# DLRM tower: finer-grained table loading and splitting for the one-hot lookups, an earlier switch of the last lookup feature, and a narrower stationary operand in the dot stage

A Trainium2 kernel in raw Bass, reviewed for correctness before it was run.

## The reference

~~~python
import numpy as np
import jax
import jax.numpy as jnp
def _softmax(x, axis=-1):
    return jax.nn.softmax(x, axis=axis)
def _gelu(x):
    return jax.nn.gelu(x, approximate=True)
def _silu(x):
    return jax.nn.silu(x)
def _sigmoid(x):
    return jax.nn.sigmoid(x)
def _layernorm(x, axis=-1, eps=1e-05):
    m = jnp.mean(x, axis=axis, keepdims=True)
    v = jnp.var(x, axis=axis, keepdims=True)
    return (x - m) / jnp.sqrt(v + eps)
def _scatter_add(tgt, idx, src, axis=0):
    return tgt.at[idx].add(src)
def _segment_sum(src, seg, n):
    return jax.ops.segment_sum(src, seg, n)
kernel_name = 'mk_dlrm_tower_d1_rec_r8_e823e0'
def setup_inputs(seed: int=0):
    np.random.seed(seed)
    _w = jnp.asarray
    def _rec_inputs():
        import jax
        import jax.numpy as jnp
        _tk = jax.random.key(seed)
        ids = jnp.stack([jax.random.randint(jax.random.fold_in(_tk, 200 + f), (512,), 0, v, jnp.int32) for f, v in enumerate([12500, 1250, 125000, 1000, 12500, 1250, 1250, 1000, 12500, 1000, 1250, 12500, 1250, 1250, 1000, 1000, 1250, 12500, 1250, 1250, 12500, 12500, 1000, 1000, 1250, 1250])], axis=1)
        tbl_0 = 0.05 * jax.random.normal(jax.random.fold_in(_tk, 500 + 0), (12500, 128), jnp.float32)
        tbl_1 = 0.05 * jax.random.normal(jax.random.fold_in(_tk, 500 + 1), (1250, 128), jnp.float32)
        tbl_2 = 0.05 * jax.random.normal(jax.random.fold_in(_tk, 500 + 2), (125000, 128), jnp.float32)
        tbl_3 = 0.05 * jax.random.normal(jax.random.fold_in(_tk, 500 + 3), (1000, 128), jnp.float32)
        tbl_4 = 0.05 * jax.random.normal(jax.random.fold_in(_tk, 500 + 4), (12500, 128), jnp.float32)
        tbl_5 = 0.05 * jax.random.normal(jax.random.fold_in(_tk, 500 + 5), (1250, 128), jnp.float32)
        tbl_6 = 0.05 * jax.random.normal(jax.random.fold_in(_tk, 500 + 6), (1250, 128), jnp.float32)
        tbl_7 = 0.05 * jax.random.normal(jax.random.fold_in(_tk, 500 + 7), (1000, 128), jnp.float32)
        tbl_8 = 0.05 * jax.random.normal(jax.random.fold_in(_tk, 500 + 8), (12500, 128), jnp.float32)
        tbl_9 = 0.05 * jax.random.normal(jax.random.fold_in(_tk, 500 + 9), (1000, 128), jnp.float32)
        tbl_10 = 0.05 * jax.random.normal(jax.random.fold_in(_tk, 500 + 10), (1250, 128), jnp.float32)
        tbl_11 = 0.05 * jax.random.normal(jax.random.fold_in(_tk, 500 + 11), (12500, 128), jnp.float32)
        tbl_12 = 0.05 * jax.random.normal(jax.random.fold_in(_tk, 500 + 12), (1250, 128), jnp.float32)
        tbl_13 = 0.05 * jax.random.normal(jax.random.fold_in(_tk, 500 + 13), (1250, 128), jnp.float32)
        tbl_14 = 0.05 * jax.random.normal(jax.random.fold_in(_tk, 500 + 14), (1000, 128), jnp.float32)
        tbl_15 = 0.05 * jax.random.normal(jax.random.fold_in(_tk, 500 + 15), (1000, 128), jnp.float32)
        tbl_16 = 0.05 * jax.random.normal(jax.random.fold_in(_tk, 500 + 16), (1250, 128), jnp.float32)
        tbl_17 = 0.05 * jax.random.normal(jax.random.fold_in(_tk, 500 + 17), (12500, 128), jnp.float32)
        tbl_18 = 0.05 * jax.random.normal(jax.random.fold_in(_tk, 500 + 18), (1250, 128), jnp.float32)
        tbl_19 = 0.05 * jax.random.normal(jax.random.fold_in(_tk, 500 + 19), (1250, 128), jnp.float32)
        tbl_20 = 0.05 * jax.random.normal(jax.random.fold_in(_tk, 500 + 20), (12500, 128), jnp.float32)
        tbl_21 = 0.05 * jax.random.normal(jax.random.fold_in(_tk, 500 + 21), (12500, 128), jnp.float32)
        tbl_22 = 0.05 * jax.random.normal(jax.random.fold_in(_tk, 500 + 22), (1000, 128), jnp.float32)
        tbl_23 = 0.05 * jax.random.normal(jax.random.fold_in(_tk, 500 + 23), (1000, 128), jnp.float32)
        tbl_24 = 0.05 * jax.random.normal(jax.random.fold_in(_tk, 500 + 24), (1250, 128), jnp.float32)
        tbl_25 = 0.05 * jax.random.normal(jax.random.fold_in(_tk, 500 + 25), (1250, 128), jnp.float32)
        _rk = jax.random.fold_in(_tk, 7)
        r_dense_features = -0.000520686 + 1.00062 * jax.random.normal(jax.random.fold_in(_rk, 101), (512, 128), jnp.float32)
        W_top1 = 0.0405887 * jax.random.normal(jax.random.fold_in(_tk, 801), (607, 512), jnp.float32)
        W_top2 = 0.0441942 * jax.random.normal(jax.random.fold_in(_tk, 802), (512, 256), jnp.float32)
        W_top3 = 0.0625 * jax.random.normal(jax.random.fold_in(_tk, 803), (256, 1), jnp.float32)
        b_top1 = jnp.zeros((512,), jnp.float32)
        b_top2 = jnp.zeros((256,), jnp.float32)
        return (r_dense_features, ids, tbl_0, tbl_1, tbl_2, tbl_3, tbl_4, tbl_5, tbl_6, tbl_7, tbl_8, tbl_9, tbl_10, tbl_11, tbl_12, tbl_13, tbl_14, tbl_15, tbl_16, tbl_17, tbl_18, tbl_19, tbl_20, tbl_21, tbl_22, tbl_23, tbl_24, tbl_25, W_top1, b_top1, W_top2, b_top2, W_top3)
    r_dense_features, ids, tbl_0, tbl_1, tbl_2, tbl_3, tbl_4, tbl_5, tbl_6, tbl_7, tbl_8, tbl_9, tbl_10, tbl_11, tbl_12, tbl_13, tbl_14, tbl_15, tbl_16, tbl_17, tbl_18, tbl_19, tbl_20, tbl_21, tbl_22, tbl_23, tbl_24, tbl_25, W_top1, b_top1, W_top2, b_top2, W_top3 = _rec_inputs()
    def _L0_rec_setup():
        import jax, jax.numpy as jnp
        import numpy as np
        B, F, D = (2048, 26, 128)
        key = jax.random.key(seed)
        k1, k2 = jax.random.split(key)
        dense_features = jax.random.normal(k1, (B, D), dtype=jnp.float32)
        sparse_values = jax.random.normal(k2, (B, F, D), dtype=jnp.float32)
        return {'dense_features': dense_features, 'sparse_values': sparse_values}
    _L0_rec_all = _L0_rec_setup()
    _L0_rec_in = {k: v for k, v in _L0_rec_all.items() if k in ()}
    del _L0_rec_all
    return {'r_dense_features': r_dense_features, 'ids': ids, 'tbl_0': tbl_0, 'tbl_1': tbl_1, 'tbl_2': tbl_2, 'tbl_3': tbl_3, 'tbl_4': tbl_4, 'tbl_5': tbl_5, 'tbl_6': tbl_6, 'tbl_7': tbl_7, 'tbl_8': tbl_8, 'tbl_9': tbl_9, 'tbl_10': tbl_10, 'tbl_11': tbl_11, 'tbl_12': tbl_12, 'tbl_13': tbl_13, 'tbl_14': tbl_14, 'tbl_15': tbl_15, 'tbl_16': tbl_16, 'tbl_17': tbl_17, 'tbl_18': tbl_18, 'tbl_19': tbl_19, 'tbl_20': tbl_20, 'tbl_21': tbl_21, 'tbl_22': tbl_22, 'tbl_23': tbl_23, 'tbl_24': tbl_24, 'tbl_25': tbl_25, 'W_top1': W_top1, 'b_top1': b_top1, 'W_top2': W_top2, 'b_top2': b_top2, 'W_top3': W_top3}
def reference(r_dense_features, ids, tbl_0, tbl_1, tbl_2, tbl_3, tbl_4, tbl_5, tbl_6, tbl_7, tbl_8, tbl_9, tbl_10, tbl_11, tbl_12, tbl_13, tbl_14, tbl_15, tbl_16, tbl_17, tbl_18, tbl_19, tbl_20, tbl_21, tbl_22, tbl_23, tbl_24, tbl_25, W_top1, b_top1, W_top2, b_top2, W_top3):
    import jax
    import jax.numpy as jnp
    def _L0_rec_ref(dense_features, sparse_values):
        import jax, jax.numpy as jnp
        import numpy as np
        B, F, D = (2048, 26, 128)
        sd = jnp.einsum('bfd,bd->bf', sparse_values, dense_features)
        ss = jnp.einsum('bfd,bgd->bfg', sparse_values, sparse_values)
        iu, ju = jnp.triu_indices(F, k=1)
        pairs = ss[:, iu, ju]
        return jnp.concatenate([dense_features, sd, pairs], axis=1)
    e = jnp.stack([tbl_0[ids[:, 0]], tbl_1[ids[:, 1]], tbl_2[ids[:, 2]], tbl_3[ids[:, 3]], tbl_4[ids[:, 4]], tbl_5[ids[:, 5]], tbl_6[ids[:, 6]], tbl_7[ids[:, 7]], tbl_8[ids[:, 8]], tbl_9[ids[:, 9]], tbl_10[ids[:, 10]], tbl_11[ids[:, 11]], tbl_12[ids[:, 12]], tbl_13[ids[:, 13]], tbl_14[ids[:, 14]], tbl_15[ids[:, 15]], tbl_16[ids[:, 16]], tbl_17[ids[:, 17]], tbl_18[ids[:, 18]], tbl_19[ids[:, 19]], tbl_20[ids[:, 20]], tbl_21[ids[:, 21]], tbl_22[ids[:, 22]], tbl_23[ids[:, 23]], tbl_24[ids[:, 24]], tbl_25[ids[:, 25]]], axis=1)
    z = _L0_rec_ref(r_dense_features, e)
    z = z.reshape(z.shape[0], -1)
    h = jnp.concatenate([z, r_dense_features], axis=1)
    h = jnp.maximum(h @ W_top1 + b_top1, 0.0)
    h = jnp.maximum(h @ W_top2 + b_top2, 0.0)
    y = h @ W_top3
    return y
_drawn_inputs = setup_inputs
def setup_inputs(seed=0):
    import zlib
    import numpy as np
    out = dict(_drawn_inputs(seed))
    spreads = {'b_top1': (0.0, 0.1), 'b_top2': (0.0, 0.1)}
    factors = {}
    for name, (base, spread) in spreads.items():
        noise = np.random.default_rng([zlib.crc32(name.encode()), seed]).standard_normal(out[name].shape)
        drawn = base * np.exp(spread * noise) if base else spread * noise
        out[name] = jnp.asarray(drawn.astype(out[name].dtype))
    for name, factor in factors.items():
        out[name] = (out[name] * factor).astype(out[name].dtype)
    return out
~~~

## The kernel before

This version passed the check below.

~~~python
import concourse.bass as bass
from concourse import mybir
from concourse.alu_op_type import AluOpType as ALU
from contextlib import ExitStack
P = 128
BATCH, F, D = 512, 26, 128
H1, H2 = 512, 256
TILES = BATCH // P
TABLE_ROWS = [12500, 1250, 125000, 1000, 12500, 1250, 1250, 1000, 12500, 1000, 1250, 12500, 1250,
              1250, 1000, 1000, 1250, 12500, 1250, 1250, 12500, 12500, 1000, 1000, 1250, 1250]
ROWS = 1000
LOOKUPS = 7
ONEHOT = [f for f in range(F) if TABLE_ROWS[f] == ROWS][:LOOKUPS]
LATE_TILE = 2
GATHERED = [f for f in range(F) if f not in ONEHOT]
SLOT_FEATURE = [None] + ONEHOT + GATHERED
LATE_SLOT = len(ONEHOT)
SLOTS = len(SLOT_FEATURE)
WIDTH = 32
FIRST_GATHERED = 1 + len(ONEHOT)
FULL = ROWS // P
REST = ROWS - FULL * P
CHUNKS = FULL + 1
SPANS = [(slice(0, FULL), P), (FULL, REST)]
PARTS = 3
TABLE_SLOTS = 3
WARM_UP = 8
GROUP = 4
def groups_of(tile):
    slots = list(range(FIRST_GATHERED if tile >= LATE_TILE else LATE_SLOT, SLOTS))
    out, end = [], []
    if tile == TILES - 1:
        end = [[slots.pop()]]
    while slots:
        n = GROUP - (len(slots) % GROUP > 0)
        out.append(slots[:n])
        del slots[:n]
    return out + end
GROUPS = [groups_of(c) for c in range(TILES)]
def lookup_columns(t):
    return slice(LATE_TILE * P if 1 + t == LATE_SLOT else 0, BATCH)
QUAD = 4
QUADS = P // QUAD
UNIT = 4
UNITS = QUADS // UNIT
MOVING = SLOTS - 1
CUTS = [(0, 1, 1), (1, 3, 4), (4, 3, 7), (7, 3, 10), (10, 4, 14), (14, 4, 18), (18, 4, 22), (22, 4, 26)]
CUT_CELL = [sum(n * w for _, n, w in CUTS[:cut]) for cut in range(len(CUTS) + 1)]
CHUNKS_OF_PAIRS = CUT_CELL[-1] // P
HIGH_CUTS, LOW_CUTS = [7, 6, 5], [4, 3, 2, 1, 0]
HIGH = CUTS[HIGH_CUTS[-1]][0]
def pair_row_places():
    def source(i, j):
        a, b = SLOT_FEATURE[i], SLOT_FEATURE[j]
        if a is None:
            return D + b
        a, b = min(a, b), max(a, b)
        return D + F + a * (F - 1) - a * (a - 1) // 2 + (b - a - 1)
    return [(CUT_CELL[cut] + (jj - first) * width + i, source(i, jj + 1))
            for cut, (first, n, width) in enumerate(CUTS)
            for jj in range(first, first + n) for i in range(jj + 1)]
def schedule():
    last = len(ONEHOT) - 1
    groups = [[("group", c, g) for g in range(len(GROUPS[c]))] for c in range(TILES)]
    prepare = [("prepare", t, 0) for t in range(len(ONEHOT))]
    onehot = [("onehot", t, 0) for t in range(len(ONEHOT))]
    out = [prepare[0], prepare[1]]
    waiting = groups[0][:]
    def take(n):
        out.extend(waiting[:n])
        del waiting[:n]
    for t in range(last):
        out.append(onehot[t])
        if t + 2 <= last:
            out.append(prepare[t + 2])
        if t == 0:
            out.append(("dense", 0, 0))
        else:
            take(1)
        if t == 3:
            out.append(("fold", 0, 0))
    take(len(waiting))
    waiting = [g for tile in groups[1:] for g in tile]
    take(FILL[0])
    for c in range(TILES):
        out += [("dots", c, u) for u in range(UNITS)] + [("pack", c, 0)]
        if c:
            out.append(("hidden2", c - 1, 0))
        if c == LAST_TILE:
            out.append(("hidden1_dense", c, 0))
        if c == 0:
            out.append(onehot[last])
        take(FILL[1] if c else FILL[2])
        out.append(("pairs", c, 0))
        if c:
            out.append(("score", c - 1, 0))
        take(FILL[3] if c else FILL[4])
        out.append(("hidden1", c, 0))
        if c < LAST_TILE:
            end = sum(len(tile) for tile in groups[c + 2:])
            take(max(0, len(waiting) - end))
        out.append(("hidden1", c, 1))
    return out + [("hidden2", LAST_TILE, 0), ("score", LAST_TILE, 0)]
FILL = [2, 2, 2, 2, 1]
LAST_TILE = TILES - 1
SCHEDULE = schedule()
PASSING = [s for s in SCHEDULE if s[0] in ("onehot", "group", "score")]
def is_early_lookup(item):
    return item[0] == "onehot" and lookup_columns(item[1]).start == 0
RING = 3
RING_ITEMS = [s for s in PASSING if not is_early_lookup(s)]
EARLY_LOOKUPS = [s for s in PASSING if is_early_lookup(s)]
def evacuator(item):
    kind, c, g = item
    if kind == "score":
        return "vector"
    if kind == "onehot" or c == 0:
        return "scalar"
    return "vector" if g % 2 else "scalar"
def evacuations(items):
    return {who: sum(evacuator(x) == who for x in items) for who in ("vector", "scalar")}
def last_user(item):
    line = EARLY_LOOKUPS if item in EARLY_LOOKUPS else RING_ITEMS
    n = line.index(item) - RING
    if n < 0:
        return None
    who = evacuator(line[n])
    return who, evacuations(PASSING[:PASSING.index(line[n]) + 1])[who]
def before(item):
    needed = [x for x in PASSING if x[0] == "onehot" or x[0] == "group" and x[1] <= item[1]]
    if item[1] < LATE_TILE:
        needed = [x for x in needed if x[0] == "group" or is_early_lookup(x)]
    out = {}
    for who in ("vector", "scalar"):
        mine = [x for x in needed if evacuator(x) == who]
        if mine:
            out[who] = evacuations(PASSING[:PASSING.index(mine[-1]) + 1])[who]
    return out
def dlrm_tower(nc, ids_dram, dense_dram, onehot_ids_dram, tables, w1_dram, w2_dram, small_dram, out):
    F32, BF16, F16, I32 = mybir.dt.float32, mybir.dt.bfloat16, mybir.dt.float16, mybir.dt.int32
    ACT = mybir.ActivationFunctionType
    ctx = ExitStack()
    with ctx:
        def sb(name, shape, dt):
            return ctx.enter_context(nc.sbuf_tensor(name, shape, dt))
        def sem(name):
            return ctx.enter_context(nc.semaphore(name))
        nt = len(ONEHOT)
        ids = sb("ids", [P, TILES * F], I32)
        gathered = sb("gathered", [P, TILES, SLOTS - LATE_SLOT, D], F32)
        ident = sb("ident", [P, P], F32)
        row_id = sb("row_id", [P, CHUNKS], F32)
        id_words = sb("id_words", [P, 2, BATCH], I32)
        id_half = sb("id_half", [P, 2, BATCH], F16)
        table = sb("table", [P, TABLE_SLOTS, CHUNKS, D], F32)
        rest = sb("rest", [P, 2, CHUNKS, D], F32)
        low = sb("low", [P, 2, CHUNKS, D], BF16)
        hot = sb("hot", [P, 2, CHUNKS, BATCH], BF16)
        feat = sb("feat", [P, BATCH, WIDTH], F32)
        dense_t = sb("dense_t", [P, BATCH], F32)
        dots = sb("dots", [P, 2, MOVING, QUADS], F32)
        turned = sb("turned", [P, MOVING, WIDTH], F32)
        packed = sb("packed", [P, CHUNKS_OF_PAIRS * P], F32)
        pairs = sb("pairs", [P, 2, CHUNKS_OF_PAIRS, P], F32)
        h1 = sb("h1", [P, H1 // P, BATCH], F32)
        h2 = sb("h2", [P, H2 // P, BATCH], F32)
        w1 = sb("w1", [P, CHUNKS_OF_PAIRS + 2, H1], F32)
        w1_dense = sb("w1_dense", [P, H1], F32)
        w2 = sb("w2", [P, H1 // P, H2], F32)
        small = sb("small", [P, 8], F32)
        y = sb("y", [1, BATCH], F32)
        ring = [ctx.enter_context(nc.psum_tensor(f"ring{i}", [P, 512], F32)) for i in range(RING)]
        dot_banks = [ctx.enter_context(nc.psum_tensor(f"dots{i}", [P, 512], F32)) for i in range(RING)]
        bank_a = ctx.enter_context(nc.psum_tensor("bank_a", [P, 512], F32))
        bank_b = ctx.enter_context(nc.psum_tensor("bank_b", [P, 512], F32))
        ids_in, dense_in, small_in, w1_in, w2_in = (sem(n) for n in (
            "ids_in", "dense_in", "small_in", "w1_in", "w2_in"))
        ident_made, rows_made, ident_zero = sem("ident_made"), sem("rows_made"), sem("ident_zero")
        id_words_in = [sem(f"id_words_in{i}") for i in range(2)]
        id_half_made = sem("id_half_made")
        hot_made = sem("hot_made")
        table_in = [sem(f"table_in{i}") for i in range(TABLE_SLOTS)]
        rest_made, low_made = sem("rest_made"), sem("low_made")
        gather_in = [[sem(f"gather_in{c}_{g}") for g in range(len(GROUPS[c]))] for c in range(TILES)]
        ring_full, lookup_full = sem("ring_full"), sem("lookup_full")
        bank_put = {"vector": sem("bank_put_vector"), "scalar": sem("bank_put_scalar")}
        pads_zero, dense_put = sem("pads_zero"), sem("dense_put")
        dots_full = sem("dots_full")
        dots_put = {"vector": sem("dots_put_vector"), "scalar": sem("dots_put_scalar")}
        turned_made = sem("turned_made")
        packed_put = {"vector": sem("packed_put_vector"), "scalar": sem("packed_put_scalar")}
        w1_dense_made = sem("w1_dense_made")
        STAGES = ("pairs", "hidden1", "hidden2")
        a_full = {s: sem(f"{s}_a_full") for s in STAGES}
        b_full = {s: sem(f"{s}_b_full") for s in STAGES}
        a_put = {s: sem(f"{s}_a_put") for s in STAGES}
        b_put = {s: sem(f"{s}_b_put") for s in STAGES}
        stored = sem("stored")
        block = ctx.enter_context(nc.Block())
        @block.sync
        def _(sp):
            sp.dma_start(ids[:, :], ids_dram).then_inc(ids_in, 16)
            def load_ids(t):
                if t >= 2:
                    sp.wait_ge(id_half_made, t - 1)
                sp.dma_start(id_words[:, t % 2, :],
                             onehot_ids_dram[t:t + 1, :].broadcast_to([P, BATCH])).then_inc(id_words_in[t % 2], 16)
            def load_table(t):
                if t >= TABLE_SLOTS:
                    sp.wait_ge(rest_made, t - TABLE_SLOTS + 1)
                    sp.wait_ge(lookup_full, t - TABLE_SLOTS + 1)
                src = tables[ONEHOT[t]]
                sp.dma_start(table[:, t % TABLE_SLOTS, 0:FULL, :],
                             src[0:FULL * P, :].rearrange("(p n) d -> p n d", n=FULL)).then_inc(table_in[t % TABLE_SLOTS], 16)
                sp.dma_start(table[0:REST, t % TABLE_SLOTS, FULL, :], src[FULL * P:ROWS, :]).then_inc(table_in[t % TABLE_SLOTS], 16)
            load_ids(0)
            load_table(0)
            sp.dma_start(dense_t[:, :], dense_dram).then_inc(dense_in, 16)
            load_ids(1)
            load_table(1)
            load_ids(2)
            load_table(2)
            sp.dma_start(w1[:, :, :], w1_dram).then_inc(w1_in, 16)
            for t in range(3, nt):
                load_ids(t)
                load_table(t)
            sp.dma_start(small[:, :], small_dram).then_inc(small_in, 16)
            sp.dma_start(w2[:, :, :], w2_dram.rearrange("(k p) n -> p k n", p=P)).then_inc(w2_in, 16)
            for who, count in evacuations(PASSING).items():
                sp.wait_ge(bank_put[who], count)
            sp.dma_start(out, y[0:1, :]).then_inc(stored, 16)
            sp.wait_ge(stored, 16)
        @block.gpsimd
        def _(pool):
            nc.gpsimd.memset(ident[:, :], 0.0).then_inc(ident_zero, 1)
            pool.wait_ge(ident_zero, 1)
            nc.gpsimd.affine_select(out=ident[:, :], in_=ident[:, :], compare_op=ALU.not_equal, fill=1.0,
                                    base=0, pattern=[[-1, P]], channel_multiplier=1).then_inc(ident_made, 1)
            nc.gpsimd.iota(row_id[:, 0:FULL], pattern=[[1, FULL]], base=0, channel_multiplier=FULL,
                           allow_small_or_imprecise_dtypes=True).then_inc(rows_made, 1)
            nc.gpsimd.iota(row_id[:, FULL:CHUNKS], pattern=[[1, 1]], base=FULL * P, channel_multiplier=1,
                           allow_small_or_imprecise_dtypes=True).then_inc(rows_made, 1)
            pool.wait_ge(ids_in, 16)
            for c in range(TILES):
                for g, slots in enumerate(GROUPS[c]):
                    for s in slots:
                        f = SLOT_FEATURE[s]
                        nc.gpsimd.indirect_dma_start(
                            out=gathered[:, c, s - LATE_SLOT, :], out_offset=None, in_=tables[f],
                            in_offset=bass.IndirectOffsetOnAxis(ap=ids[:, c * F + f:c * F + f + 1], axis=0),
                        ).then_inc(gather_in[c][g], 16)
        def top_half(words):
            if len(words.shape) == 3:
                return words.bitcast(BF16).rearrange("p n (d half) -> p n d half", half=2)[:, :, :, 1]
            return words.bitcast(BF16).rearrange("p (d half) -> p d half", half=2)[:, :, 1]
        def passing_bank(item):
            if item in EARLY_LOOKUPS:
                n = EARLY_LOOKUPS.index(item)
                return dot_banks[n % RING], lookup_full, n + 1
            n = RING_ITEMS.index(item)
            return ring[n % RING], ring_full, n + 1
        def hidden_banks(c):
            return (bank_a, bank_b) if c < LAST_TILE else (dot_banks[0], dot_banks[1])
        def put_item(engine, copy, item):
            kind, c, g = item
            bank, full, count = passing_bank(item)
            engine.wait_ge(full, count)
            if kind == "score":
                last = copy(y[0:1, c * P:(c + 1) * P], bank[0:1, 0:P])
            elif kind == "onehot":
                cols = lookup_columns(c)
                last = copy(feat[:, cols, 1 + c].rearrange("p (c q k) -> p c k q", q=QUADS, k=QUAD),
                            bank[:, cols].rearrange("p (c k q) -> p c k q", k=QUAD, q=QUADS))
            else:
                s, w = GROUPS[c][g][0], len(GROUPS[c][g])
                last = copy(feat[:, c * P:(c + 1) * P, s:s + w].rearrange("p (q k) s -> p k q s", k=QUAD),
                            bank[:, 0:w * P].rearrange("p (s k q) -> p k q s", s=w, k=QUAD))
            last.then_inc(bank_put[evacuator(item)], 1)
        def put_dots(engine, copy, c, u, quarters, who):
            n = c * UNITS + u
            engine.wait_ge(dots_full, n + 1)
            if c >= 2 and u == 0:
                engine.wait_ge(turned_made, 2 * (c - 1))
            src = dot_banks[n % RING][:, :].rearrange("p (q m) -> p q m", q=UNIT)
            for k in quarters:
                part = slice(WIDTH * k, WIDTH * (k + 1))
                last = copy(dots[part, c % 2, 0:MOVING, UNIT * u:UNIT * (u + 1)],
                            src[part, :, k * MOVING:(k + 1) * MOVING].rearrange("p q m -> p m q"))
            last.then_inc(dots_put[who], 1)
        def pack(engine, copy, c, cuts, who):
            if c:
                engine.wait_ge(b_full["pairs"], c)
            for cut in cuts:
                first, n, width = CUTS[cut]
                cells = packed[:, CUT_CELL[cut]:CUT_CELL[cut + 1]].rearrange("p (j i) -> p j i", i=width)
                copy(cells, turned[:, first:first + n, 0:width]).then_inc(packed_put[who], 1)
        @block.scalar
        def _(act):
            def relu(dst, src, bias):
                return nc.scalar.activation(dst, src, ACT.Relu, bias=bias)
            for item in SCHEDULE:
                kind, c, g = item
                if kind == "prepare":
                    act.wait_ge(id_words_in[c % 2], 16 * (c // 2 + 1))
                    if c >= 2:
                        act.wait_ge(hot_made, CHUNKS * (c - 1))
                    nc.scalar.copy(id_half[:, c % 2, :], id_words[:, c % 2, :]).then_inc(id_half_made, 1)
                elif kind == "dense":
                    act.wait_ge(dense_in, 16)
                    nc.scalar.copy(feat[:, :, 0].rearrange("p (c q k) -> p c k q", q=QUADS, k=QUAD),
                                   dense_t[:, :].rearrange("p (c k q) -> p c k q", k=QUAD, q=QUADS)).then_inc(dense_put, 1)
                elif item in PASSING and evacuator(item) == "scalar":
                    put_item(act, nc.scalar.copy, item)
                elif kind == "dots":
                    put_dots(act, nc.scalar.copy, c, g, (0, 1), "scalar")
                elif kind == "pack":
                    act.wait_ge(turned_made, 2 * c + 1)
                    pack(act, nc.scalar.copy, c, HIGH_CUTS, "scalar")
                elif kind == "pairs":
                    act.wait_ge(a_full["pairs"], c + 1)
                    nc.scalar.copy(pairs[:, c % 2, 2, :], bank_a[:, 0:P]).then_inc(a_put["pairs"], 1)
                elif kind == "hidden1" and g == 0:
                    act.wait_ge(a_full["hidden1"], c + 1)
                    act.wait_ge(small_in, 16)
                    for n in range(2):
                        last = relu(h1[:, n, c * P:(c + 1) * P], hidden_banks(c)[0][:, n * P:(n + 1) * P],
                                    small[:, n:n + 1])
                    last.then_inc(a_put["hidden1"], 1)
                elif kind == "hidden2":
                    act.wait_ge(a_full["hidden2"], c + 1)
                    relu(h2[:, 0, c * P:(c + 1) * P], bank_a[:, 0:P], small[:, 4:5]).then_inc(a_put["hidden2"], 1)
                    if c < LAST_TILE:
                        act.wait_ge(b_full["hidden2"], c + 1)
                        relu(h2[:, 1, c * P:(c + 1) * P], bank_b[:, 0:P], small[:, 5:6]).then_inc(b_put["hidden2"], 1)
        @block.vector
        def _(dve):
            def relu(dst, src, bias):
                return nc.vector.tensor_scalar(dst, src, bias, 0.0, ALU.add, ALU.max)
            nc.vector.memset(feat[:, :, SLOTS:WIDTH], 0.0).then_inc(pads_zero, 1)
            for item in SCHEDULE:
                kind, c, g = item
                if kind == "prepare":
                    dve.wait_ge(id_half_made, c + 1)
                    if c == 0:
                        dve.wait_ge(rows_made, 2)
                    if c >= 2:
                        dve.wait_ge(lookup_full, c - 1)
                    cols = lookup_columns(c)
                    for n in range(CHUNKS):
                        k = P if n < FULL else REST
                        nc.vector.tensor_scalar(hot[0:k, c % 2, n, cols], id_half[0:k, c % 2, cols],
                                                row_id[0:k, n:n + 1], None, ALU.is_equal).then_inc(hot_made, 1)
                    dve.wait_ge(table_in[c % TABLE_SLOTS], 32 * (c // TABLE_SLOTS + 1))
                    for n, k in SPANS:
                        last = nc.vector.tensor_tensor(rest[0:k, c % 2, n, :], table[0:k, c % TABLE_SLOTS, n, :],
                                                       top_half(table[0:k, c % TABLE_SLOTS, n, :]), ALU.subtract)
                    last.then_inc(rest_made, 1)
                    dve.wait_ge(rest_made, c + 1)
                    for n, k in SPANS:
                        last = nc.vector.tensor_tensor(low[0:k, c % 2, n, :], rest[0:k, c % 2, n, :],
                                                       top_half(rest[0:k, c % 2, n, :]), ALU.subtract)
                    last.then_inc(low_made, 1)
                elif item in PASSING and evacuator(item) == "vector":
                    put_item(dve, nc.vector.tensor_copy, item)
                elif kind == "dots":
                    put_dots(dve, nc.vector.tensor_copy, c, g, (2, 3), "vector")
                elif kind == "fold":
                    dve.wait_ge(w1_in, 16)
                    nc.vector.tensor_tensor(w1_dense[:, :], w1[:, CHUNKS_OF_PAIRS, :], w1[:, CHUNKS_OF_PAIRS + 1, :],
                                            ALU.add).then_inc(w1_dense_made, 1)
                elif kind == "pack":
                    dve.wait_ge(dots_put["scalar"], (c + 1) * UNITS)
                    dve.wait_ge(dots_put["vector"], (c + 1) * UNITS)
                    if c:
                        dve.wait_ge(packed_put["scalar"], c * len(HIGH_CUTS))
                        dve.wait_ge(packed_put["vector"], c * len(LOW_CUTS))
                    for part in (slice(HIGH, MOVING), slice(0, HIGH)):
                        nc.vector.transpose(turned[:, part, :], dots[:, c % 2, part, :]).then_inc(turned_made, 1)
                    dve.wait_ge(turned_made, 2 * c + 2)
                    pack(dve, nc.vector.tensor_copy, c, LOW_CUTS, "vector")
                elif kind == "pairs":
                    dve.wait_ge(b_full["pairs"], c + 1)
                    nc.vector.tensor_copy(pairs[:, c % 2, 0:2, :],
                                          bank_b[:, 0:2 * P].rearrange("p (n b) -> p n b", n=2)).then_inc(b_put["pairs"], 1)
                elif kind == "hidden1" and g == 1:
                    dve.wait_ge(b_full["hidden1"], c + 1)
                    dve.wait_ge(small_in, 16)
                    for n in range(2):
                        last = relu(h1[:, 2 + n, c * P:(c + 1) * P], hidden_banks(c)[1][:, n * P:(n + 1) * P],
                                    small[:, 2 + n:3 + n])
                    last.then_inc(b_put["hidden1"], 1)
                elif kind == "hidden2" and c == LAST_TILE:
                    dve.wait_ge(b_full["hidden2"], c + 1)
                    dve.wait_ge(b_put["hidden2"], c)
                    relu(h2[:, 1, c * P:(c + 1) * P], bank_b[:, 0:P], small[:, 5:6]).then_inc(b_put["hidden2"], 1)
        @block.tensor
        def _(pe):
            def first_layer(c, n, dense_part, pairs_part):
                dst = hidden_banks(c)[n // 2][:, (n % 2) * P:(n % 2 + 1) * P]
                ns = slice(n * P, (n + 1) * P)
                if dense_part:
                    last = nc.tensor.matmul(dst, w1_dense[:, ns], dense_t[:, c * P:(c + 1) * P],
                                            start=pairs_part or n % 2 == 0, stop=False, skip_group_check=True)
                if pairs_part:
                    for chunk in range(CHUNKS_OF_PAIRS):
                        last = nc.tensor.matmul(dst, w1[:, chunk, ns], pairs[:, c % 2, chunk, :], start=False,
                                                stop=(chunk == CHUNKS_OF_PAIRS - 1), skip_group_check=True)
                return last
            pe.wait_ge(ident_made, 1)
            for _ in range(WARM_UP):
                nc.tensor.matmul(bank_a[:, 0:P], ident[:, :], ident[:, :], start=True, stop=True)
            for item in SCHEDULE:
                kind, c, g = item
                cols = slice(c * P, (c + 1) * P)
                if item in PASSING:
                    bank, full, _ = passing_bank(item)
                    free = last_user(item)
                    if free:
                        pe.wait_ge(bank_put[free[0]], free[1])
                if kind == "onehot":
                    pe.wait_ge(table_in[c % TABLE_SLOTS], 32 * (c // TABLE_SLOTS + 1))
                    cols = lookup_columns(c)
                    for part in range(PARTS):
                        if part == 1:
                            pe.wait_ge(rest_made, c + 1)
                        if part == 2:
                            pe.wait_ge(low_made, c + 1)
                        for n in range(CHUNKS):
                            k = P if n < FULL else REST
                            if part == 0:
                                pe.wait_ge(hot_made, CHUNKS * c + n + 1)
                                weights = top_half(table[0:k, c % TABLE_SLOTS, n, :])
                            elif part == 1:
                                weights = top_half(rest[0:k, c % 2, n, :])
                            else:
                                weights = low[0:k, c % 2, n, :]
                            last = nc.tensor.matmul(bank[:, cols], weights, hot[0:k, c % 2, n, cols],
                                                    start=(part == 0 and n == 0),
                                                    stop=(part == PARTS - 1 and n == CHUNKS - 1))
                    last.then_inc(full, 1)
                elif kind == "group":
                    pe.wait_ge(gather_in[c][g], 16 * len(GROUPS[c][g]))
                    for n, s in enumerate(GROUPS[c][g]):
                        last = nc.tensor.transpose(bank[:, n * P:(n + 1) * P], gathered[:, c, s - LATE_SLOT, :],
                                                   ident[:, :])
                    last.then_inc(full, 1)
                elif kind == "dots":
                    n = c * UNITS + g
                    if g == 0:
                        for who, count in before(item).items():
                            if count:
                                pe.wait_ge(bank_put[who], count)
                        if c == 0:
                            pe.wait_ge(pads_zero, 1)
                            pe.wait_ge(dense_put, 1)
                    if n >= RING:
                        pe.wait_ge(dots_put["scalar"], n - RING + 1)
                        pe.wait_ge(dots_put["vector"], n - RING + 1)
                    for q in range(UNIT):
                        b = c * P + (g * UNIT + q) * QUAD
                        still = feat[:, b:b + QUAD, :].rearrange("p b s -> p (b s)")
                        last = nc.tensor.matmul(dot_banks[n % RING][:, q * P:q * P + QUAD * MOVING], still,
                                                feat[:, b:b + QUAD, 1:SLOTS], start=True, stop=True)
                    last.then_inc(dots_full, 1)
                elif kind == "pairs":
                    if c:
                        pe.wait_ge(a_put["hidden2"], c)
                        pe.wait_ge(b_put["hidden2"], c)
                    pe.wait_ge(packed_put["scalar"], len(HIGH_CUTS) * (c + 1))
                    nc.tensor.transpose(bank_a[:, 0:P], packed[:, 2 * P:3 * P], ident[:, :]).then_inc(a_full["pairs"], 1)
                    nc.tensor.transpose(bank_b[:, P:2 * P], packed[:, P:2 * P], ident[:, :])
                    pe.wait_ge(packed_put["vector"], len(LOW_CUTS) * (c + 1))
                    nc.tensor.transpose(bank_b[:, 0:P], packed[:, 0:P], ident[:, :]).then_inc(b_full["pairs"], 1)
                elif kind == "hidden1_dense":
                    pe.wait_ge(dots_put["scalar"], TILES * UNITS)
                    pe.wait_ge(dots_put["vector"], TILES * UNITS)
                    for n in range(H1 // P):
                        first_layer(c, n, True, False)
                elif kind == "hidden1":
                    if c == 0:
                        pe.wait_ge(w1_dense_made, 1)
                    pe.wait_ge(a_put["pairs"], c + 1)
                    pe.wait_ge(b_put["pairs"], c + 1)
                    for n in (2 * g, 2 * g + 1):
                        last = first_layer(c, n, c < LAST_TILE, True)
                    last.then_inc((a_full, b_full)[g]["hidden1"], 1)
                elif kind == "hidden2":
                    if c == 0:
                        pe.wait_ge(w2_in, 16)
                    pe.wait_ge(a_put["hidden1"], c + 1)
                    if c < LAST_TILE:
                        pe.wait_ge(b_put["hidden1"], c + 1)
                    for half in range(2):
                        if half:
                            pe.wait_ge(b_put["hidden1"], c + 1)
                        for m, bank in enumerate((bank_a, bank_b)):
                            for n in (2 * half, 2 * half + 1):
                                last = nc.tensor.matmul(bank[:, 0:P], w2[:, n, m * P:(m + 1) * P], h1[:, n, cols],
                                                        start=(n == 0), stop=(n == H1 // P - 1))
                            if half:
                                last.then_inc((a_full, b_full)[m]["hidden2"], 1)
                elif kind == "score":
                    pe.wait_ge(a_put["hidden2"], c + 1)
                    pe.wait_ge(b_put["hidden2"], c + 1)
                    for m in range(H2 // P):
                        last = nc.tensor.matmul(bank[0:1, 0:P], small[:, 6 + m:7 + m], h2[:, m, cols],
                                                start=(m == 0), stop=(m == H2 // P - 1))
                    last.then_inc(full, 1)
def kernel(**inputs):
    import numpy as np
    import concourse.bacc as bacc
    from concourse.bass_utils import run_bass_kernel_spmd as run
    x = {name: np.asarray(a) for name, a in inputs.items()}
    w1 = x["W_top1"]
    w1_tiles = np.zeros((P, CHUNKS_OF_PAIRS + 2, H1), w1.dtype)
    for cell, row in pair_row_places():
        w1_tiles[cell % P, cell // P] = w1[row]
    w1_tiles[:, CHUNKS_OF_PAIRS] = w1[0:D]
    w1_tiles[:, CHUNKS_OF_PAIRS + 1] = w1[w1.shape[0] - D:]
    small = np.concatenate([x["b_top1"].reshape(-1, P).T, x["b_top2"].reshape(-1, P).T,
                            x["W_top3"].reshape(-1, P).T], axis=1)
    arrays = {
        "ids": x["ids"].reshape(TILES, P, F).transpose(1, 0, 2).reshape(P, TILES * F),
        "dense": x["r_dense_features"].T,
        "onehot_ids": x["ids"].T[ONEHOT],
        "w1": w1_tiles, "w2": x["W_top2"], "small": small,
    }
    arrays.update({f"tbl_{f}": x[f"tbl_{f}"] for f in range(F)})
    arrays = {name: np.ascontiguousarray(a) for name, a in arrays.items()}
    nc = bacc.Bacc("TRN2", target_bir_lowering=False, num_devices=1)
    ap = {name: nc.dram_tensor("in_" + name, a.shape, mybir.dt.from_np(a.dtype), kind="ExternalInput").ap()
          for name, a in arrays.items()}
    out = nc.dram_tensor("scores", (BATCH, 1), mybir.dt.float32, kind="ExternalOutput").ap()
    dlrm_tower(nc, ap["ids"], ap["dense"], ap["onehot_ids"], [ap[f"tbl_{f}"] for f in range(F)],
               ap["w1"], ap["w2"], ap["small"], out.rearrange("b o -> o b"))
    result = run(nc, [{"in_" + name: a for name, a in arrays.items()}], core_ids=[0])
    return result.results[0]["scores"]
~~~

## The change

The change lets the first one-hot lookup start sooner. Table 0 arrives in three DMAs, the later tables in two, and the vector and tensor engines wait piece by piece on counts from `pieces_until` instead of for a whole table. The last lookup feature is now looked up for tiles 1 to 3 and gathered only for tile 0. The dot matmuls drop the five pad columns of the last quadrant (`STILL` = 123), and a one-time memset of the last quadrant of `dots` supplies the zeros that the transpose still reads.

~~~diff
--- before.py
+++ after.py
@@ -10,9 +10,9 @@
               1250, 1000, 1000, 1250, 12500, 1250, 1250, 12500, 12500, 1000, 1000, 1250, 1250]
 ROWS = 1000
 LOOKUPS = 7
 ONEHOT = [f for f in range(F) if TABLE_ROWS[f] == ROWS][:LOOKUPS]
-LATE_TILE = 2
+LATE_TILE = 1
 GATHERED = [f for f in range(F) if f not in ONEHOT]
 SLOT_FEATURE = [None] + ONEHOT + GATHERED
 LATE_SLOT = len(ONEHOT)
 SLOTS = len(SLOT_FEATURE)
@@ -20,13 +20,19 @@
 FIRST_GATHERED = 1 + len(ONEHOT)
 FULL = ROWS // P
 REST = ROWS - FULL * P
 CHUNKS = FULL + 1
-SPANS = [(slice(0, FULL), P), (FULL, REST)]
+LAST_PIECE = (FULL, CHUNKS, REST)
+def pieces_of(t):
+    whole = [(0, 4, P), (4, FULL, P)] if t == 0 else [(0, FULL, P)]
+    return whole + [LAST_PIECE]
 PARTS = 3
 TABLE_SLOTS = 3
-WARM_UP = 8
+WARM_UP = 10
 GROUP = 4
+def pieces_until(t, chunk, every=1):
+    earlier = sum(len(pieces_of(u)) for u in range(t % every, t, every))
+    return earlier + sum(first <= chunk for first, _, _ in pieces_of(t))
 def groups_of(tile):
     slots = list(range(FIRST_GATHERED if tile >= LATE_TILE else LATE_SLOT, SLOTS))
     out, end = [], []
     if tile == TILES - 1:
@@ -43,8 +49,9 @@
 QUADS = P // QUAD
 UNIT = 4
 UNITS = QUADS // UNIT
 MOVING = SLOTS - 1
+STILL = (QUAD - 1) * WIDTH + SLOTS
 CUTS = [(0, 1, 1), (1, 3, 4), (4, 3, 7), (7, 3, 10), (10, 4, 14), (14, 4, 18), (18, 4, 22), (22, 4, 26)]
 CUT_CELL = [sum(n * w for _, n, w in CUTS[:cut]) for cut in range(len(CUTS) + 1)]
 CHUNKS_OF_PAIRS = CUT_CELL[-1] // P
 HIGH_CUTS, LOW_CUTS = [7, 6, 5], [4, 3, 2, 1, 0]
@@ -100,9 +107,9 @@
             end = sum(len(tile) for tile in groups[c + 2:])
             take(max(0, len(waiting) - end))
         out.append(("hidden1", c, 1))
     return out + [("hidden2", LAST_TILE, 0), ("score", LAST_TILE, 0)]
-FILL = [2, 2, 2, 2, 1]
+FILL = [2, 2, 2, 1, 1]
 LAST_TILE = TILES - 1
 SCHEDULE = schedule()
 PASSING = [s for s in SCHEDULE if s[0] in ("onehot", "group", "score")]
 def is_early_lookup(item):
@@ -183,9 +190,9 @@
         rest_made, low_made = sem("rest_made"), sem("low_made")
         gather_in = [[sem(f"gather_in{c}_{g}") for g in range(len(GROUPS[c]))] for c in range(TILES)]
         ring_full, lookup_full = sem("ring_full"), sem("lookup_full")
         bank_put = {"vector": sem("bank_put_vector"), "scalar": sem("bank_put_scalar")}
-        pads_zero, dense_put = sem("pads_zero"), sem("dense_put")
+        pads_zero, dots_zero, dense_put = sem("pads_zero"), sem("dots_zero"), sem("dense_put")
         dots_full = sem("dots_full")
         dots_put = {"vector": sem("dots_put_vector"), "scalar": sem("dots_put_scalar")}
         turned_made = sem("turned_made")
         packed_put = {"vector": sem("packed_put_vector"), "scalar": sem("packed_put_scalar")}
@@ -206,14 +213,16 @@
                 sp.dma_start(id_words[:, t % 2, :],
                              onehot_ids_dram[t:t + 1, :].broadcast_to([P, BATCH])).then_inc(id_words_in[t % 2], 16)
             def load_table(t):
                 if t >= TABLE_SLOTS:
-                    sp.wait_ge(rest_made, t - TABLE_SLOTS + 1)
+                    sp.wait_ge(rest_made, pieces_until(t - TABLE_SLOTS, CHUNKS))
                     sp.wait_ge(lookup_full, t - TABLE_SLOTS + 1)
-                src = tables[ONEHOT[t]]
-                sp.dma_start(table[:, t % TABLE_SLOTS, 0:FULL, :],
-                             src[0:FULL * P, :].rearrange("(p n) d -> p n d", n=FULL)).then_inc(table_in[t % TABLE_SLOTS], 16)
-                sp.dma_start(table[0:REST, t % TABLE_SLOTS, FULL, :], src[FULL * P:ROWS, :]).then_inc(table_in[t % TABLE_SLOTS], 16)
+                for first, end, rows in pieces_of(t):
+                    if rows == P:
+                        src = tables[ONEHOT[t]][0:FULL * P, :].rearrange("(p n) d -> p n d", n=FULL)[:, first:end, :]
+                    else:
+                        src = tables[ONEHOT[t]][FULL * P:ROWS, :].rearrange("(p n) d -> p n d", n=1)
+                    sp.dma_start(table[0:rows, t % TABLE_SLOTS, first:end, :], src).then_inc(table_in[t % TABLE_SLOTS], 16)
             load_ids(0)
             load_table(0)
             sp.dma_start(dense_t[:, :], dense_dram).then_inc(dense_in, 16)
             load_ids(1)
@@ -282,9 +291,9 @@
             if c >= 2 and u == 0:
                 engine.wait_ge(turned_made, 2 * (c - 1))
             src = dot_banks[n % RING][:, :].rearrange("p (q m) -> p q m", q=UNIT)
             for k in quarters:
-                part = slice(WIDTH * k, WIDTH * (k + 1))
+                part = slice(WIDTH * k, min(WIDTH * (k + 1), STILL))
                 last = copy(dots[part, c % 2, 0:MOVING, UNIT * u:UNIT * (u + 1)],
                             src[part, :, k * MOVING:(k + 1) * MOVING].rearrange("p q m -> p m q"))
             last.then_inc(dots_put[who], 1)
         def pack(engine, copy, c, cuts, who):
@@ -349,23 +358,26 @@
                     for n in range(CHUNKS):
                         k = P if n < FULL else REST
                         nc.vector.tensor_scalar(hot[0:k, c % 2, n, cols], id_half[0:k, c % 2, cols],
                                                 row_id[0:k, n:n + 1], None, ALU.is_equal).then_inc(hot_made, 1)
-                    dve.wait_ge(table_in[c % TABLE_SLOTS], 32 * (c // TABLE_SLOTS + 1))
-                    for n, k in SPANS:
-                        last = nc.vector.tensor_tensor(rest[0:k, c % 2, n, :], table[0:k, c % TABLE_SLOTS, n, :],
-                                                       top_half(table[0:k, c % TABLE_SLOTS, n, :]), ALU.subtract)
-                    last.then_inc(rest_made, 1)
-                    dve.wait_ge(rest_made, c + 1)
-                    for n, k in SPANS:
-                        last = nc.vector.tensor_tensor(low[0:k, c % 2, n, :], rest[0:k, c % 2, n, :],
-                                                       top_half(rest[0:k, c % 2, n, :]), ALU.subtract)
-                    last.then_inc(low_made, 1)
+                    for first, end, rows in pieces_of(c):
+                        dve.wait_ge(table_in[c % TABLE_SLOTS], 16 * pieces_until(c, first, TABLE_SLOTS))
+                        whole = table[0:rows, c % TABLE_SLOTS, first:end, :]
+                        nc.vector.tensor_tensor(rest[0:rows, c % 2, first:end, :], whole, top_half(whole),
+                                                ALU.subtract).then_inc(rest_made, 1)
+                    for first, end, rows in pieces_of(c):
+                        dve.wait_ge(rest_made, pieces_until(c, first))
+                        part = rest[0:rows, c % 2, first:end, :]
+                        nc.vector.tensor_tensor(low[0:rows, c % 2, first:end, :], part, top_half(part),
+                                                ALU.subtract).then_inc(low_made, 1)
                 elif item in PASSING and evacuator(item) == "vector":
                     put_item(dve, nc.vector.tensor_copy, item)
                 elif kind == "dots":
+                    if (c, g) == (0, 0):
+                        dve.wait_ge(dots_zero, 1)
                     put_dots(dve, nc.vector.tensor_copy, c, g, (2, 3), "vector")
                 elif kind == "fold":
+                    nc.vector.memset(dots[(QUAD - 1) * WIDTH:P, :, :, :], 0.0).then_inc(dots_zero, 1)
                     dve.wait_ge(w1_in, 16)
                     nc.vector.tensor_tensor(w1_dense[:, :], w1[:, CHUNKS_OF_PAIRS, :], w1[:, CHUNKS_OF_PAIRS + 1, :],
                                             ALU.add).then_inc(w1_dense_made, 1)
                 elif kind == "pack":
@@ -417,17 +429,19 @@
                     free = last_user(item)
                     if free:
                         pe.wait_ge(bank_put[free[0]], free[1])
                 if kind == "onehot":
-                    pe.wait_ge(table_in[c % TABLE_SLOTS], 32 * (c // TABLE_SLOTS + 1))
                     cols = lookup_columns(c)
                     for part in range(PARTS):
-                        if part == 1:
-                            pe.wait_ge(rest_made, c + 1)
-                        if part == 2:
-                            pe.wait_ge(low_made, c + 1)
                         for n in range(CHUNKS):
                             k = P if n < FULL else REST
+                            if n in [first for first, _, _ in pieces_of(c)]:
+                                if part == 0:
+                                    pe.wait_ge(table_in[c % TABLE_SLOTS], 16 * pieces_until(c, n, TABLE_SLOTS))
+                                elif part == 1:
+                                    pe.wait_ge(rest_made, pieces_until(c, n))
+                                else:
+                                    pe.wait_ge(low_made, pieces_until(c, n))
                             if part == 0:
                                 pe.wait_ge(hot_made, CHUNKS * c + n + 1)
                                 weights = top_half(table[0:k, c % TABLE_SLOTS, n, :])
                             elif part == 1:
@@ -457,10 +471,10 @@
                         pe.wait_ge(dots_put["scalar"], n - RING + 1)
                         pe.wait_ge(dots_put["vector"], n - RING + 1)
                     for q in range(UNIT):
                         b = c * P + (g * UNIT + q) * QUAD
-                        still = feat[:, b:b + QUAD, :].rearrange("p b s -> p (b s)")
-                        last = nc.tensor.matmul(dot_banks[n % RING][:, q * P:q * P + QUAD * MOVING], still,
+                        still = feat[:, b:b + QUAD, :].rearrange("p b s -> p (b s)")[:, 0:STILL]
+                        last = nc.tensor.matmul(dot_banks[n % RING][0:STILL, q * P:q * P + QUAD * MOVING], still,
                                                 feat[:, b:b + QUAD, 1:SLOTS], start=True, stop=True)
                     last.then_inc(dots_full, 1)
                 elif kind == "pairs":
                     if c:
~~~

## The check

The check is the build for the chip, then a run in the instruction-level simulator with its race detector on. The run must end, and the outputs must be finite and agree with the reference within bounds. The ways it can end:

A. it passes
B. a data race: two accesses to the same memory (SBUF, PSUM or DRAM) that nothing orders, a PSUM bank conflict among them
C. a semaphore race: a wait that different increments can meet, or an increment or clear that is not ordered with a wait and can change what the wait sees
D. deadlock or hang: instructions wait on each other for ever, whether the build finds the cycle, the simulator stops, or the run times out
E. NaN or inf turns up in an output or on the way
F. wrong values: finite, but they differ from the reference by more than the check allows
G. a read of memory that was never written or still holds another tile's data, or an access out of bounds
H. the build refuses the kernel: no space, an operand or instruction that the hardware rules do not allow, or a check of the builder such as low-precision accumulation
I. the chip stops the program with an error

## The review, before the run

**Waits on `table_in` (least trust).** `load_table` issues all pieces of one table back to back, each with `.then_inc(table_in[t % TABLE_SLOTS], 16)`.
- Table 0 has pieces (0,4), (4,7) and (7,8), so three DMAs are in flight on `table_in[0]`. Every other table has two.
- The old code waited for 32, the sum of both, which only both completions can reach.
- The new code waits for `16 * pieces_until(c, first, TABLE_SLOTS)`: 16, 32, 48 for table 0, 16 then 32 for tables 1 and 2, 64 then 80 for table 3.
- All but the last count of each table are partial. PE (`pe.wait_ge(table_in[...], 16 * pieces_until(c, n, TABLE_SLOTS))`) and DVE both use them.

Nothing orders the completions of these DMAs. The Trainium skill's "DMA: Bandwidth & Descriptors" says completion is not FIFO per issuing engine, and that a partial count can be filled by another DMA in flight on the same semaphore.

Worked for table 1: the first piece spans 128 partitions and uses 16 engines. The second spans 104, whose largest divisor up to 16 is 13, so the sequencer posts 3 at once. Thirteen engines of the first piece plus those 3 make 16 while three engines' data has not landed. Treating each DMA as one +16, the short 104-row piece can still finish first and meet the wait meant for the large one.

The rest of the kernel avoids this pattern. `gather_in` has one semaphore per group and is waited on in full; `id_words_in` and `table_in` have one per slot. Only a checker that takes same-queue DMAs as completing in order would accept it.

**`rest_made` and `low_made`.** Only DVE increments them, in program order, so partial counts are sound. Table 0 gives 1, 2, 3 and table 1 gives 4, 5. `load_table(3)` waits for `pieces_until(0, CHUNKS)` = 3 and `lookup_full` 1; table 4 waits for 5. Reuse of table slots is safe.

**Reuse of `rest`, `low` and `hot`.** `dve.wait_ge(lookup_full, c - 1)` still covers lookup c-2. Every chunk lies in a piece whose first chunk carries the wait. Safe.

**`LATE_TILE` = 1.**
- Tile 0 has 20 gathered slots in 5 groups, tiles 1 and 2 have 19 in 5, and tile 3 has 6 groups.
- `lookup_columns(6)` is 128:512, and 384 = 3·32·4 fits the rearrange.
- `onehot[6]` follows pack 0 and precedes dots 1. `before` for tile 1 includes it through the scalar count of group (1,4). Safe.

**Schedule and deadlock.** After tile 0, 16-2-2-1 = 11 groups remain, equal to 5+6, so tile 1 is complete. With `FILL[3]` = 1, tile 1 takes 2+1+2 and leaves 6. Ring waits name earlier items only. No cycle found.

**`STILL`.** The output is `dot_banks[...][0:STILL, ...]`, and quarter 3 reads partitions 96 to 122, so unwritten PSUM is not read. Pad columns inside the first three quarters are still zeroed in `feat`.

**`dots` pads.** The memset covers partitions 96 to 127 of both buffers in "fold", before dots 0. `dve.wait_ge(dots_zero, 1)` orders it before DVE's copies and later transposes. ScalarE writes only partitions 0 to 63. No uninitialised read.

**PSUM flags.** The first `hidden1_dense` matmul covers 128 partitions with start set, so the bank's written-bits clear as before. The two extra warm-up matmuls touch only `bank_a`, ahead of its first use.

**Shapes.** `[104,1,128]` matches on both DMA sides. `top_half` takes its three-dimensional branch for every vector piece and the two-dimensional one for PE weights. Row numbering still matches `row_id`.

**Numerics.** The three-part split and the sums are unchanged.

Everything closes except the partial DMA counts.

Chances: A 29%, B 9%, C 55%, D 2%, E 1%, F 1%, G 1%, H 2%, I 0%.
Forecast: C

## The result

The version failed with a semaphore race.

~~~text
SemaphoreRace: PE (I-903) waits for semaphore $112 table_in0 >= 16, which can be met by SP (I-54) (incremented it to 16) and also by SP (I-56) (incremented it to 48): on hardware the wait may pass after either.
~~~

## The repair

A later version passed the same check. Against the failing version:

~~~diff
--- before.py
+++ after.py
@@ -29,9 +29,8 @@
 TABLE_SLOTS = 3
 WARM_UP = 10
 GROUP = 4
-def pieces_until(t, chunk, every=1):
-    earlier = sum(len(pieces_of(u)) for u in range(t % every, t, every))
-    return earlier + sum(first <= chunk for first, _, _ in pieces_of(t))
+def pieces_until(t, chunk):
+    return sum(len(pieces_of(u)) for u in range(t)) + sum(first <= chunk for first, _, _ in pieces_of(t))
 def groups_of(tile):
     slots = list(range(FIRST_GATHERED if tile >= LATE_TILE else LATE_SLOT, SLOTS))
     out, end = [], []
@@ -186,7 +185,7 @@
         id_words_in = [sem(f"id_words_in{i}") for i in range(2)]
         id_half_made = sem("id_half_made")
         hot_made = sem("hot_made")
-        table_in = [sem(f"table_in{i}") for i in range(TABLE_SLOTS)]
+        table_in = [{first: sem(f"table_in{i}_{first}") for first in (0, 4, FULL)} for i in range(TABLE_SLOTS)]
         rest_made, low_made = sem("rest_made"), sem("low_made")
         gather_in = [[sem(f"gather_in{c}_{g}") for g in range(len(GROUPS[c]))] for c in range(TILES)]
         ring_full, lookup_full = sem("ring_full"), sem("lookup_full")
@@ -221,7 +220,8 @@
                         src = tables[ONEHOT[t]][0:FULL * P, :].rearrange("(p n) d -> p n d", n=FULL)[:, first:end, :]
                     else:
                         src = tables[ONEHOT[t]][FULL * P:ROWS, :].rearrange("(p n) d -> p n d", n=1)
-                    sp.dma_start(table[0:rows, t % TABLE_SLOTS, first:end, :], src).then_inc(table_in[t % TABLE_SLOTS], 16)
+                    sp.dma_start(table[0:rows, t % TABLE_SLOTS, first:end, :], src).then_inc(
+                        table_in[t % TABLE_SLOTS][first], 16)
             load_ids(0)
             load_table(0)
             sp.dma_start(dense_t[:, :], dense_dram).then_inc(dense_in, 16)
@@ -360,7 +360,7 @@
                         nc.vector.tensor_scalar(hot[0:k, c % 2, n, cols], id_half[0:k, c % 2, cols],
                                                 row_id[0:k, n:n + 1], None, ALU.is_equal).then_inc(hot_made, 1)
                     for first, end, rows in pieces_of(c):
-                        dve.wait_ge(table_in[c % TABLE_SLOTS], 16 * pieces_until(c, first, TABLE_SLOTS))
+                        dve.wait_ge(table_in[c % TABLE_SLOTS][first], 16 * (c // TABLE_SLOTS + 1))
                         whole = table[0:rows, c % TABLE_SLOTS, first:end, :]
                         nc.vector.tensor_tensor(rest[0:rows, c % 2, first:end, :], whole, top_half(whole),
                                                 ALU.subtract).then_inc(rest_made, 1)
@@ -436,7 +436,7 @@
                             k = P if n < FULL else REST
                             if n in [first for first, _, _ in pieces_of(c)]:
                                 if part == 0:
-                                    pe.wait_ge(table_in[c % TABLE_SLOTS], 16 * pieces_until(c, n, TABLE_SLOTS))
+                                    pe.wait_ge(table_in[c % TABLE_SLOTS][n], 16 * (c // TABLE_SLOTS + 1))
                                 elif part == 1:
                                     pe.wait_ge(rest_made, pieces_until(c, n))
                                 else:
~~~

## Which parts matter

Each of these was run through the same check:

- the repair without its part at lines 32 to 34 (from `def pieces_until(t, chunk, every=1):`) of the failing version: passed the check

## Why

**The fault.** Three DMAs in flight share one semaphore, and two engines wait on partial sums of it. `load_table` loops over `pieces_of(t)` and gives each DMA `.then_inc(table_in[t % TABLE_SLOTS], 16)`. For table 0 the pieces are (0,4), (4,7) and (7,8), so `table_in[0]` rises by 16 three times, to 48. SP issues the three back to back, and nothing between them waits.

PE waits with `pe.wait_ge(table_in[c % TABLE_SLOTS], 16 * pieces_until(c, n, TABLE_SLOTS))`. In the first lookup, at part 0 and chunk 0, `pieces_until(0, 0, 3)` is 1, so the wait is for 16. On slot 0 no other PE wait asks for 16: the rest of table 0 asks for 32 and 48, table 3 for 64 and 80, table 6 for 96 and 112. The reported wait is therefore this one.

The message says SP I-54 brought the semaphore to 16 and I-56 to 48. Only table 0's DMAs move slot 0 up to 48, so by count these are its first and third pieces. The wait is meant for the first. The third adds the same 16, and nothing orders its completion after the first's. If the third completes first, the wait passes while `table[:, 0, 0:4, :]` may still be landing, and PE loads weights from it.

**The same pattern elsewhere.** DVE waits on the same counts before its subtraction. Tables 1 to 6 have two pieces each, so the first count of each is also partial. The last count of each table is sound. It needs every piece, and the next table of that slot is issued only after `rest_made` and `lookup_full` show the old one consumed. The earlier version waited for 32, the sum of both DMAs, and passed.

**The repair.** `table_in` becomes, per slot, a dictionary of semaphores keyed by the piece's first chunk. The DMA increments `table_in[t % TABLE_SLOTS][first]`. DVE waits on `[first]` and PE on `[n]`, both for `16 * (c // TABLE_SLOTS + 1)`.

On slot 0 the semaphores for pieces 0 and 7 reach 16, 32, 48 for tables 0, 3 and 6. The one for piece 4 reaches 16 once. The waits in `load_table` keep one DMA in flight per semaphore, so each count names exactly one DMA. This is a cure: piecewise waiting remains, and every wait on `table_in` now proves that its own bytes have landed.

**What is not part of it.** The rewrite of `pieces_until` is tidying; the repair without it passed. With the default `every=1`, the old body sums over `range(0, t)`, as the new one does. The change of semaphore list, the increment and the two waits belong together; leaving out any one of them is not run.

**Not settled.** The message does not say why I-56 is named and the second piece is not. Whether the DVE waits or those of later tables would be reported on their own is not run.

## On a chip

It would be a real hazard on a chip: the Trainium skill's "DMA: Bandwidth & Descriptors" says completion is not FIFO per issuing engine, and reports stale data on trn2 when two in-flight DMAs shared a semaphore and a partial count was waited on. Here PE or DVE could read table rows that had not landed and give wrong scores. No chip run of this kernel is shown, so how often that would happen is unknown.

## The review in hindsight

The forecast was right. The deciding step was to compare each wait with the total in flight: "The old code waited for 32, the sum of both, which only both completions can reach", against "16, 32, 48 for table 0". It then noted that nothing orders the completions, and separated these partial counts from those on `rest_made` and `low_made`, which one engine increments in program order.

The worked example used table 1 and holds there. The wait reported is on table 0, where `pieces_of(0)` puts three DMAs on `table_in[0]` and the very first wait, for 16, can be met by the third piece. The remark that the 104-row piece can finish first covers this case in general terms but was not applied to table 0.

## What to carry to other kernels

When one load is split into several DMAs so that consumers can start earlier, look at the semaphore as well as the counts. A wait for the full sum on a shared semaphore needs every piece, provided that nothing else that increments it can be in flight; a wait for part of it does not say which DMA has landed, even when one engine issued them all. Give each in-flight piece its own semaphore, and check that a piece is not issued again until its earlier waits have passed and the readers of its buffer have finished. Partial counts remained acceptable here for `rest_made` and `low_made`, which a single compute engine increments in order.
